# A change to a kernel

A Trainium2 kernel in raw Bass. Each change is traced through the code before it is run; then its result is given, and at the end why.

## The inputs

The reference program's inputs, by name, type and shape:

~~~text
x: float32 [6250, 256]
src: int32 [200000]
dst: int32 [200000]
edge_weight: float32 [200000]
L0_gnn_W1: float32 [256, 256]
L0_gnn_W2: float32 [256, 256]
L0_mix_wq: float32 [256, 256]
L0_mix_wk: float32 [256, 256]
L0_mix_wv: float32 [256, 256]
L0_mix_wo: float32 [256, 256]
L0_mix_bo: float32 [256]
L0_mix_ln_k_g: float32 [64]
L0_mix_ln_k_b: float32 [64]
L0_mix_ln_v_g: float32 [64]
L0_mix_ln_v_b: float32 [64]
L0_ffn_gate_w: float32 [256, 16]
L0_ffn_gate_b: float32 [16]
L0_ffn_w1: float32 [16, 256, 512]
L0_ffn_b1: float32 [16, 512]
L0_ffn_w2: float32 [16, 512, 256]
L0_ffn_b2: float32 [16, 256]
L0_ffn_gamma: float32 [256]
L0_ffn_beta: float32 [256]
~~~

## The kernel

This version passes the check below. Parts that the changes do not touch are left out, as marked.

~~~python
from contextlib import ExitStack
import concourse.bass as bass
from concourse import mybir
F32 = mybir.dt.float32
I32 = mybir.dt.int32
U32 = mybir.dt.uint32
ALU = mybir.AluOpType
ACT = mybir.ActivationFunctionType
AX = mybir.AxisListType
P = 128
N = 6250
D = 256
E = 200000
T = -(-N // P)
NP = T * P
HD = 64
H2 = 2 * D // HD
CG = 8
GB = 4
NG = -(-E // (P * CG * GB)) * GB
NCH = NG * CG
EP = NCH * P
NI = NG // GB
X = 16
FF = 512
ST = (2 * NP) // P + X - 1
SLOTS = ST * P
RW = D + 4
NONE = 2 * NP
EPS = 1e-5
STEPS = 2 * NG * T
CT = 7
NC = T // CT
assert NC * CT == T
assert NI == T and T % 2 == 1 and ST % 2 == 1
DG = NG // 2
class Links:
    def __init__(self, eng, sem):
        self.eng, self.sem, self.at, self.n = eng, sem, 0, 0
    def link(self, ins):
        ins.then_inc(self.sem, 1)
        self.n += 1
        self.eng.wait_ge(self.sem, self.at + self.n)
    def post(self, ins):
        ins.then_inc(self.sem, 1)
        self.n += 1
    def until(self, back):
        self.eng.wait_ge(self.sem, self.at + (self.n - back))
    def turn(self, i, per):
        self.at = self.base + i * per
        self.n = 0
    def enter(self):
        self.base = self.at + self.n
    def leave(self, turns, per):
        assert self.n == per, self.n
        self.at, self.n = self.base + turns * per, 0
def in_pairs(eng, n, tile):
    for b in range(2):
        tile(b, b, 0)
    with eng.Fori(1, n // 2) as j:
        for b in range(2):
            tile(j * 2 + b, b, j)
    tile(n - 1, 0, n // 2)
def wait_from(eng, sem, value):
    if not isinstance(value, int) or value > 0:
        eng.wait_ge(sem, value)
def gps_layer(nc, x, src_t, dst_t, dst_g, wt_t, w1t, gw2, wq, wkv_t, wo_t, bo, kv_g, kv_b,
              gate_w, gate_b, w1, b1_t, w2, b2, gamma, beta, out):
    with ExitStack() as ctx:
        def sb(name, shape, dt=F32):
            return ctx.enter_context(nc.sbuf_tensor(name, shape, dt))
        def sem(name):
            return ctx.enter_context(nc.semaphore(name))
        def dram(name, shape, dt=F32):
            return nc.dram_tensor(name, shape, dt, kind="Internal").ap()
        sums = ctx.enter_context(nc.psum_tensor("sums", [P, 1024], F32))
        bank = [ctx.enter_context(nc.psum_tensor(f"bank{n}", [P, 512], F32)) for n in range(1, 7)]
# ... lines 78 to 80 left out
        base_d = dram("base_d", [NP, D])
        x1_d = dram("x1_d", [NP, D])
        y_d = dram("y_d", [NP, D])
        sched_d = dram("sched_d", [NG, 2], I32)
        ys_d = dram("ys_d", [SLOTS, RW])
        eo_d = dram("eo_d", [2 * NP, D])
        srcs = sb("srcs", [P, NCH + GB * CG], I32)
        dsti = sb("dsti", [P, NCH], I32)
        dstf = sb("dstf", [P, NCH])
# ... lines 90 to 123 left out
        hot = [sb(f"hot{k}", [P, P]) for k in range(CG)]
        scr = sb("scr", [P, 64])
        scr_a = sb("scr_a", [P, 3])
        hot2 = [sb(f"osum{b}", [P, D])[:] for b in range(2)]
# ... lines 128 to 139 left out
        rsa = sb("rsa", [P, T])
        def whole(b):
            return gath[b][:, :, :].rearrange("p c d -> p (c d)")
        we1 = [whole(b)[:, 0:2 * FF].rearrange("p (a f) -> p a f", a=2) for b in range(2)]
        we2 = [whole(b)[:, 2 * FF - 0:2 * FF + 4 * D].rearrange("p (a f) -> p a f", a=4) for b in range(2)]
        hT = [whole(2 + b)[:, 0:512].rearrange("p (a f) -> p a f", a=4) for b in range(2)]
        eo = [whole(2 + b)[:, 512:512 + D] for b in range(2)]
        be2 = [whole(2 + b)[:, 768:768 + D] for b in range(2)]
        ys = [whole(2 + b)[:, 1024:1024 + RW] for b in range(2)]
        be1 = [sb(f"be1{b}", [P, 4]) for b in range(2)]
        yk = [whole(b)[:, 0:2 * RW].rearrange("p (k w) -> p k w", k=2) for b in range(2)]
        cy = [[whole(b)[:, 512 + n * D:512 + (n + 1) * D] for n in range(6)] for b in range(2)]
        blank = sb("blank", [P, RW])
        plc = sb("plc", [P, T, 2, 4])
        eplc = [sb(f"eplc{b}", [P, 1], I32) for b in range(2)]
        pidx = [sb(f"pidx{b}", [P, 2], I32) for b in range(2)]
        n_r = T * X
        def rt(n, m=n_r):
            return acc[:, n * n_r:n * n_r + m]
        lg = sb("lg", [P, n_r])
        mx = [sb(f"mx{k}", [P, T]) for k in range(2)]
        ix = [sb(f"ix{k}", [P, T]) for k in range(2)]
        pw = [sb(f"pw{k}", [P, T]) for k in range(2)]
        pos = sb("pos", [P, T, 2], I32)
        posf = sb("posf", [P, T, 2])
        iota_x = sb("iota_x", [P, X])
        tok = sb("tok", [P, T, 4])
        crs = [sb(f"crs{b}", [P, 3]) for b in range(2)]
        cmv = [sb(f"cmv{b}", [P, 2]) for b in range(2)]
        nt_i = sb("nt_i", [P, X], I32)
        nt_f = sb("nt_f", [P, 3, X])
        eid = sb("eid", [1, ST], I32)
        s_wt = sem("s_wt"); s_pool = sem("s_pool"); s_pc = sem("s_pc"); s_dve = sem("s_dve")
        s_x = [sem(f"s_x{c}") for c in range(NC)]; s_xv = sem("s_xv"); s_xs = sem("s_xs")
        s_xn = sem("s_xn"); s_xst = sem("s_xst"); s_m_var = sem("s_m_var"); s_m_sd = sem("s_m_sd")
        s_sch = sem("s_sch"); s_sch_st = sem("s_sch_st"); s_sch_ld = sem("s_sch_ld"); s_tab = sem("s_tab")
        s_g = [sem(f"s_g{b}") for b in range(GB)]; s_gdone = sem("s_gdone")
        s_oh = [sem(f"s_oh{k}") for k in range(CG)]
        s_used = [sem(f"s_used{k}") for k in range(CG)]
# ... lines 179 to 183 left out
        s_w = sem("s_w"); s_wc = sem("s_wc")
        s_d_o = sem("s_d_o"); s_d_tp = sem("s_d_tp"); s_d_oT = sem("s_d_oT"); s_d_mm = sem("s_d_mm")
        s_d_ld = [sem(f"s_d_ld{b}") for b in range(2)]; s_d_x1 = sem("s_d_x1"); s_d_y = sem("s_d_y")
        s_d_st = [sem(f"s_d_st{b}") for b in range(2)]
        s_d_yt = sem("s_d_yt"); s_d_yT = sem("s_d_yT"); s_d_lg = sem("s_d_lg"); s_d_lgc = sem("s_d_lgc")
        s_r_mask = sem("s_r_mask"); s_r_mm = sem("s_r_mm"); s_r_pos = sem("s_r_pos"); s_zero = sem("s_zero")
        s_zs = sem("s_zs"); s_exp = sem("s_exp"); s_x1_st = sem("s_x1_st")
        s_y_ld = [sem(f"s_y_ld{b}") for b in range(2)]; s_sc = [sem(f"s_sc{b}") for b in range(2)]; s_pi = sem("s_pi")
        s_e_w1 = [sem(f"s_e_w1{b}") for b in range(2)]; s_e_w2 = [sem(f"s_e_w2{b}") for b in range(2)]
        s_e_x = [sem(f"s_e_x{b}") for b in range(2)]; s_e_x_free = sem("s_e_x_free"); s_e_p = sem("s_e_p")
        s_e_tp = sem("s_e_tp"); s_e_yT = sem("s_e_yT"); s_eid = sem("s_eid"); s_pd = sem("s_pd")
        s_e_h = sem("s_e_h"); s_e_hT = sem("s_e_hT"); s_e_o = sem("s_e_o"); s_e_ev = sem("s_e_ev")
        s_e_st = [sem(f"s_e_st{b}") for b in range(2)]
        s_f_ld = [sem(f"s_f_ld{b}") for b in range(2)]; s_f_xb = sem("s_f_xb"); s_f_ln = sem("s_f_ln")
        s_f_var = sem("s_f_var"); s_f_sd = sem("s_f_sd")
        s_f_out = sem("s_f_out"); s_f_st = [sem(f"s_f_st{b}") for b in range(2)]
        def group_steps(eng, g):
            row = bass.ds(g, 1)
            return (eng.value_load(tab[0:1, row, 0], min_val=0, max_val=STEPS),
                    eng.value_load(tab[0:1, row, 1], min_val=1, max_val=STEPS),
                    eng.value_load(tab[0:1, row, 2], min_val=0, max_val=STEPS + T))
        def tile_of(step, shift):
            return nc.s_assert_within(step + shift - STEPS, 0, T - 1,
                                      skip_runtime_bounds_check_because="it is a tile number")
        def rows(t, i):
            return t[bass.ds(i * P, P), :]
        consts = [(srcs[:, 0:NCH], src_t), (srcs[:, NCH:NCH + GB * CG], src_t[:, 0:GB * CG]), (dsti[:], dst_t), (wts[:], wt_t),
                  (wkv[:], wkv_t.rearrange("(a p) n -> p a n", p=P)),
                  (w1t_s[:], w1t.rearrange("(a p) n -> p a n", p=P)),
# ... lines 213 to 220 left out
        CONST = 16 * len(consts)
        block = ctx.enter_context(nc.Block())
        @block.sync
        def _(sp):
            sp.dma_start(dgr[:], dst_g).then_inc(s_sch_ld, 16)
            def block_rows(t, c):
                return t[bass.ds(c * (CT * P), CT * P), :].rearrange("(q p) d -> p q d", p=P)
            def block_sb(c):
                return acc[:, bass.ds(c * (CT * D), CT * D)].rearrange("p (q d) -> p q d", d=D)
# ... lines 230 to 243 left out
            sp.wait_ge(s_xst, 16 * NC)
            sp.dma_start(xno[0][:], rows(xn_d, 0)).then_inc(s_m_ld, 16)
            with sp.Fori(1, T) as i:
                sp.wait_ge(s_m_tp, i)
                sp.dma_start(xno[0][:], rows(xn_d, i)).then_inc(s_m_ld, 16)
            sp.wait_ge(s_acc, 1)
            sp.dma_start(h1_d.rearrange("(t p) d -> p t d", p=P),
                         acc[:].rearrange("p (t d) -> p t d", d=D)).then_inc(s_h1, 16)
            sp.wait_ge(s_m_tp, T)
            sp.dma_start(xno[0][:], rows(xn_d, 0)).then_inc(s_m_ld, 16)
            sp.dma_start(xin[0][:], rows(x, 0)).then_inc(s_m_ld, 16)
            with sp.Fori(1, T) as i:
                sp.wait_ge(s_m_tp, i + T)
                sp.dma_start(xno[0][:], rows(xn_d, i)).then_inc(s_m_ld, 16)
                sp.wait_ge(s_b_out, i)
                sp.dma_start(rows(base_d, i - 1), res[0][:]).then_inc(s_b_st, 16)
                sp.dma_start(xin[0][:], rows(x, i)).then_inc(s_m_ld, 16)
            sp.wait_ge(s_b_out, T)
            sp.dma_start(base_d[(T - 1) * P:NP, :], res[0][:]).then_inc(s_b_st, 16)
            sp.wait_ge(s_b_st, 16 * T)
            def d_load(i, b):
                sp.dma_start(xin[b][:], rows(base_d, i)).then_inc(s_d_ld[b], 16)
            d_load(0, 0)
            d_load(1, 1)
# ... lines 268 to 274 left out
            with sp.Fori(0, T // 2) as j:
                for b in range(2):
                    sp.wait_ge(s_d_y, j * 2 + b + 1)
                    sp.dma_start(rows(y_d, j * 2 + b), xno[b][:]).then_inc(s_d_st[b], 16)
            sp.wait_ge(s_d_y, T)
            sp.dma_start(rows(y_d, T - 1), xno[0][:]).then_inc(s_d_st[0], 16)
            sp.wait_ge(s_d_ld[1], 16 * (T // 2 + 1))
            sp.wait_ge(s_d_st[0], 16 * (T // 2 + 1))
            sp.wait_ge(s_d_st[1], 16 * (T // 2))
            def y_load(i, b):
                for k in range(2):
                    sp.dma_start(yk[b][:, k, 0:D], rows(y_d, i)).then_inc(s_y_ld[b], 16)
            y_load(0, 0)
            y_load(1, 1)
            with sp.Fori(0, T // 2) as j:
                for b in range(2):
                    sp.wait_ge(s_sc[b], j * 32 + 32)
                    y_load(j * 2 + 2 if b == 0 else (j * 2 + 3) % T, b)
            sp.wait_ge(s_sc[0], 32 * (T // 2 + 1))
            sp.wait_ge(s_y_ld[1], 32 * (T // 2 + 1))
            sp.wait_ge(s_eid, 1)
            def expert(i):
                return sp.value_load(eid[0:1, bass.ds(i, 1)], min_val=0, max_val=X - 1)
            def x_load(i, b):
                sp.dma_start(ys[b], rows(ys_d, i)).then_inc(s_e_x[b], 16)
            def w1_load(e, b):
                sp.dma_start(we1[b], w1[bass.ds(e, 1), :, :].rearrange("o (a p) f -> p (o a) f", p=P)
                             ).then_inc(s_e_w1[b], 16)
                sp.dma_start(be1[b][:], b1_t[bass.ds(e, 1), :, :].rearrange("o p a -> p (o a)")
                             ).then_inc(s_e_w1[b], 16)
            def w2_load(e, b):
                sp.dma_start(we2[b], w2[bass.ds(e, 1), :, :].rearrange("o (a p) f -> p (o a) f", p=P)
                             ).then_inc(s_e_w2[b], 16)
                sp.dma_start(be2[b], b2[bass.ds(e, 1), :].rearrange("o d -> (o d)").partition_broadcast(P)
                             ).then_inc(s_e_w2[b], 16)
            for b in range(2):
                e = expert(b)
                x_load(b, b)
                w1_load(e, b)
                w2_load(e, b)
            def e_turn(i, b):
                e = expert(i + 2)
                sp.wait_ge(s_e_x_free, i + 1)
                x_load(i + 2, b)
                sp.wait_ge(s_e_hT, i + 1)
                w1_load(e, b)
                sp.wait_ge(s_e_ev, i + 1)
                w2_load(e, b)
            with sp.Fori(0, ST // 2 - 1) as j:
                for b in range(2):
                    e_turn(j * 2 + b, b)
            e_turn(ST - 3, 0)
            sp.wait_ge(s_e_st[0], 16 * (ST // 2 + 1))
            sp.wait_ge(s_e_st[1], 16 * (ST // 2))
            def f_load(i, b):
                for n, t in enumerate((rows(y_d, i), rows(eo_d, i), rows(eo_d, i + T), rows(x1_d, i))):
                    sp.dma_start(cy[b][n], t).then_inc(s_f_ld[b], 16)
            f_load(0, 0)
            f_load(1, 1)
            def f_turn(i, b, nxt):
                sp.wait_ge(s_f_out, i + 1)
                sp.dma_start(rows(out, i), cy[b][5]).then_inc(s_f_st[b], 16)
                if nxt is not None:
                    f_load(nxt, b)
            with sp.Fori(0, T // 2) as j:
                for b in range(2):
                    f_turn(j * 2 + b, b, j * 2 + 2 if b == 0 else (j * 2 + 3) % T)
            f_turn(T - 1, 0, None)
            sp.wait_ge(s_f_ld[1], 64 * (T // 2 + 1))
            sp.wait_ge(s_f_st[0], 16 * (T // 2 + 1))
            sp.wait_ge(s_f_st[1], 16 * (T // 2))
        @block.gpsimd
        def _(pool):
            pool.iota(iota_n[:], [[1, NP]], base=0, channel_multiplier=0,
                      allow_small_or_imprecise_dtypes=True).then_inc(s_pool, 1)
            pool.iota(tok[:], [[P, T], [0, 4]], base=0, channel_multiplier=1,
                      allow_small_or_imprecise_dtypes=True).then_inc(s_pool, 1)
            pool.memset(ident[:], 0.0).then_inc(s_pc, 1)
            pool.memset(tri[:], 0.0).then_inc(s_pc, 1)
            pool.memset(ones[:], 1.0).then_inc(s_pool, 1)
# ... lines 355 to 364 left out
            for layer in range(2):
                if layer:
                    pool.wait_ge(s_h1, 16)
                table = xn_d if layer == 0 else h1_d
                with pool.Fori(0, NI) as i:
                    for b in range(GB):
                        g = i * GB + b
                        pool.wait_ge(s_gdone, g + 1 + NG * layer)
                        pool.nop(nofuse=True)
# ... lines 374 to 377 left out
            pool.wait_ge(s_r_pos, 1)
            pool.wait_ge(s_zs, 16 * -(-ST // 16))
            def scatter(i, b, n):
                pool.wait_ge(s_y_ld[b], n * 32 + 32)
                pool.tensor_copy(pidx[b][:], pos[:, bass.ds(i, 1), :].rearrange("p o k -> p (o k)")
                                 ).then_inc(s_pi, 1)
                pool.tensor_copy(yk[b][:, :, D:RW], plc[:, bass.ds(i, 1), :, :].rearrange("p o k w -> p (o k) w")
                                 ).then_inc(s_pi, 1)
                pool.wait_ge(s_pi, i * 2 + 2)
                pool.nop(nofuse=True)
                for k in range(2):
                    pool.indirect_dma_start(ys_d, bass.IndirectOffsetOnAxis(ap=pidx[b][:, k:k + 1], axis=0),
                                            yk[b][:, k, :], None).then_inc(s_sc[b], 16)
            with pool.Fori(0, T // 2) as j:
                for b in range(2):
                    scatter(j * 2 + b, b, j)
            scatter(T - 1, 0, T // 2)
            def e_scatter(i, b, n):
                pool.wait_ge(s_e_ev, i + 1)
                pool.nop(nofuse=True)
                pool.indirect_dma_start(eo_d, bass.IndirectOffsetOnAxis(ap=eplc[b][:], axis=0), eo[b], None,
                                        bounds_check=NONE - 1, oob_is_err=False).then_inc(s_e_st[b], 16)
            in_pairs(pool, ST, e_scatter)
            def c_tile(i, b, n):
                pool.wait_ge(s_f_ld[b], n * 64 + 64)
                pool.tensor_tensor(cy[b][4], cy[b][3], bet[:], ALU.add).then_inc(s_f_xb, 1)
                pool.wait_ge(s_f_xb, i + 1)
                wait_from(pool, s_f_st[b], n * 16)
                pool.wait_ge(s_f_ln, i + 1)
                pool.tensor_tensor(cy[b][5], cy[b][4], cy[b][2], ALU.add).then_inc(s_f_out, 1)
            in_pairs(pool, T, c_tile)
        @block.scalar
        def _(act):
            for dst, s in consts:
                act.dma_start(dst, s).then_inc(s_wt, 16)
            for c in range(NC):
                act.wait_ge(s_xv, c + 1)
                a = sda[:, c * CT:(c + 1) * CT]
                act.activation(a, a, ACT.Sqrt).then_inc(s_xs, 1)
            def sum_group(i, b, layer):
                before, after, shift = group_steps(act, i * GB + b + NG * layer)
                with act.Fori(before, after) as step:
                    t = tile_of(step, shift)
                    act.wait_ge(s_mm, step + 1)
                    act.activation(acc[:, bass.ds(t * D, D)], sums[:, bass.ds(step % 2 * 512, D)], ACT.Copy
                                   ).then_inc(s_ev, 1)
                act.wait_ge(s_gdone, i * GB + (b + GB + NG * layer))
                act.activation(gidx[b][:], srcs[:, bass.ds((i * GB + (b + GB)) * CG, CG)], ACT.Copy
                               ).then_inc(s_gdone, 1)
            def xn_turned(i, layer):
                act.wait_ge(s_m_tp, i + 1 + T * layer)
                if layer == 1:
                    act.wait_ge(s_m_mm, i + T)
                act.activation(xT[0][:], bank[1][:, 0:D].rearrange("p (a q) -> p a q", a=2), ACT.Copy
                               ).then_inc(s_m_xT, 1)
            def squares(i):
                act.wait_ge(s_m_mm, i + 1)
                act.activation(sq[:], bank[2][:], ACT.Square).then_inc(s_m_sq, 1)
            def roots(i):
                act.wait_ge(s_m_var, i + 1)
                act.activation(r8[:, 1, :], r8[:, 0, :], ACT.Sqrt).then_inc(s_m_sd, 1)
            act.wait_ge(s_pool, 6)
            act.wait_ge(s_wt, CONST)
            for b in range(GB):
                act.activation(gidx[b][:], srcs[:, b * CG:(b + 1) * CG], ACT.Copy).then_inc(s_gdone, 1)
            act.wait_ge(s_tab, 1)
            for layer in range(2):
                with act.Fori(0, NI) as i:
                    for b in range(GB):
# ... lines 447 to 451 left out
                        if b == 1 and layer == 0:
                            roots(i)
                act.activation(scr_a[:, 1 + layer:2 + layer], ones[:, 0:1], ACT.Copy).then_inc(s_acc, 1)
            def take(i, b):
                wait_from(act, s_d_tp, i - 1)
                act.activation(hot2[b], acc[:, bass.ds(i * D, D)], ACT.Copy).then_inc(s_d_o, 1)
            def sums_tile(i, b, n):
                if not isinstance(i, int) or i < T - 1:
                    take(i + 1, 1 - b)
                act.wait_ge(s_d_tp, i + 1)
                wait_from(act, s_d_mm, i - 1)
                act.activation(xT[b][:], bank[b][:, 0:D].rearrange("p (a q) -> p a q", a=2), ACT.Copy
                               ).then_inc(s_d_oT, 1)
            def y_tile(i, b, n):
                act.wait_ge(s_d_yt, i + 1)
                wait_from(act, s_d_lg, i - 1)
                act.activation(yT[b][:], bank[4 + b][:, 0:D].rearrange("p (a q) -> p a q", a=2), ACT.Copy
                               ).then_inc(s_d_yT, 1)
            take(0, 0)
            in_pairs(act, T, sums_tile)
            act.wait_ge(s_xv, NC + 1)
            act.activation(sda[:], sda[:], ACT.Sqrt).then_inc(s_xs, 1)
            in_pairs(act, T, y_tile)
            act.wait_ge(s_pd, 1)
            act.activation(pw[1][:], pw[1][:], ACT.Exp).then_inc(s_exp, 1)
            def e_tile(i, b, n):
                if not isinstance(i, int) or i < ST - 1:
                    turned(i + 1, 1 - b)
                act.wait_ge(s_e_h, i + 1)
                wait_from(act, s_e_o, i - 1)
                for f in range(4):
                    ins = act.activation(hT[b][:, f, :], bank[2 + b][:, f * P:(f + 1) * P], ACT.Relu,
                                         bias=be1[b][:, f:f + 1])
                ins.then_inc(s_e_hT, 1)
            def turned(i, b):
                act.wait_ge(s_e_tp, i + 1)
                act.activation(yT[b][:], bank[b][:, 0:D].rearrange("p (a q) -> p a q", a=2), ACT.Copy
                               ).then_inc(s_e_yT, 1)
            turned(0, 0)
            in_pairs(act, ST, e_tile)
            def root(i, b, n):
                act.wait_ge(s_f_var, i + 1)
                act.activation(crs[b][:, 1:2], crs[b][:, 0:1], ACT.Sqrt).then_inc(s_f_sd, 1)
            in_pairs(act, T, root)
        @block.tensor
        def _(pe):
            def transpose(ps, row_tile, signal):
                for a in range(2):
                    ins = pe.transpose(ps[:, a * P:(a + 1) * P], row_tile[:, a * P:(a + 1) * P], ident[:])
                ins.then_inc(signal, 1)
            pe.wait_ge(s_wt, CONST)
            pe.wait_ge(s_pool, 6)
            for i in range(2):
# ... lines 505 to 513 left out
            def kv_proj(i):
                pe.wait_ge(s_m_ld, i * 16 + 16)
                transpose(bank[1], xno[0], s_m_tp)
                pe.wait_ge(s_m_xT, i + 1)
                for a in range(2):
                    ins = pe.matmul(bank[2][:], xT[0][:, a, :], wkv[:, a, :], start=a == 0, stop=a == 1)
                ins.then_inc(s_m_mm, 1)
            def kv_sum(i, m):
                pe.wait_ge(s_m_kvn, i + 1)
                for p in range(2):
                    ins = pe.matmul(bank[3][:, p * P:(p + 1) * P], kvn[0:m, D + p * P:D + (p + 1) * P],
                                    kvn[0:m, p * P:(p + 1) * P], start=False, stop=False, skip_group_check=True)
                ins.then_inc(s_m_acc, 1)
            def base_rows(i):
                pe.wait_ge(s_m_ld, i * 32 + (16 * T + 32))
                transpose(bank[1], xno[0], s_m_tp)
                pe.wait_ge(s_m_xT, i + 1 + T)
                wait_from(pe, s_b_out, i)
                for a in range(2):
                    ins = pe.matmul(bank[2][:, 0:D], xT[0][:, a, :], mixm[:, a, :], start=a == 0, stop=a == 1)
                ins.then_inc(s_m_mm, 1)
            def sum_group(i, b, layer):
                before, after, shift = group_steps(pe, i * GB + b + NG * layer)
                with pe.Fori(before, after) as step:
# ... lines 538 to 546 left out
                    pe.matmul(out, ident[:], acc[:, bass.ds(t * D, D)], start=False, stop=True
                              ).then_inc(s_mm, 1)
            def edge_turn(i, layer, last):
                for b in range(GB):
                    sum_group(i, b, layer)
                    if b == 0:
                        if layer == 0:
                            kv_proj(i)
                        else:
                            base_rows(i)
                    if b == 3 and layer == 0:
                        kv_sum(i, N - (T - 1) * P if last else P)
# ... lines 559 to 575 left out
            def sums_mm(i, b):
                pe.wait_ge(s_d_oT, i + 1)
                wait_from(pe, s_d_x1, i - 1)
                for a in range(2):
                    ins = pe.matmul(bank[2 + b][:, 0:D], xT[b][:, a, :], w12[:, a, :], start=a == 0, stop=a == 1)
                ins.then_inc(s_d_mm, 1)
            def sums_tile(i, b, n):
                pe.wait_ge(s_d_o, i + 1)
                transpose(bank[b], hot2[b], s_d_tp)
                if not isinstance(i, int) or i > 0:
                    sums_mm(i - 1, 1 - b)
            def gate_mm(i, b):
                pe.wait_ge(s_d_yT, i + 1)
                wait_from(pe, s_d_lgc, i - 1)
                for a in range(2):
                    ins = pe.matmul(bank[6 + b][:, 0:X], yT[b][:, a, :], gw[:, a, :], start=a == 0, stop=a == 1)
                ins.then_inc(s_d_lg, 1)
            def y_tile(i, b, n):
                pe.wait_ge(s_d_y, i + 1)
                transpose(bank[4 + b], xno[b], s_d_yt)
                if not isinstance(i, int) or i > 0:
                    gate_mm(i - 1, 1 - b)
# ... lines 598 to 608 left out
            def turn_rows(i, b, n):
                pe.wait_ge(s_e_x[b], n * 16 + 16)
                transpose(bank[b], ys[b], s_e_tp)
            def out_mm(i, b, n):
                pe.wait_ge(s_e_w2[b], n * 32 + 32)
                pe.wait_ge(s_e_hT, i + 1)
                wait_from(pe, s_e_ev, i - 1)
                for f in range(4):
                    ins = pe.matmul(bank[4 + b][:, 0:D], hT[b][:, f, :], we2[b][:, f, :], start=f == 0,
                                    stop=f == 3)
                ins.then_inc(s_e_o, 1)
            def e_tile(i, b, n):
                if not isinstance(i, int) or i < ST - 1:
                    turn_rows(i + 1, 1 - b, n + b)
                pe.wait_ge(s_e_w1[b], n * 32 + 32)
                pe.wait_ge(s_e_yT, i + 1)
                for f in range(4):
                    for a in range(2):
                        ins = pe.matmul(bank[2 + b][:, f * P:(f + 1) * P], we1[b][:, a, f * P:(f + 1) * P],
                                        yT[b][:, a, :], start=a == 0, stop=a == 1)
                ins.then_inc(s_e_h, 1)
                if not isinstance(i, int) or i > 0:
                    out_mm(i - 1, 1 - b, n + b - 1)
# ... lines 632 to 635 left out
        def _(dve):
# ... lines 637 to 639 left out
            def mark(signal):
                c = next(marks)
                dve.memset(scr[:, c:c + 1], 0.0).then_inc(signal, 1)
            def stats(t, src):
                link(dve.bn_stats(st6[:], src))
                dve.nop(nofuse=True)
                link(dve.bn_aggr(mv[:], st6[:]))
                link(dve.tensor_copy(mva[:, t, :] if isinstance(t, int) else
                                     mva[:, bass.ds(t, 1), :].rearrange("p o m -> p (o m)"), mv[:]))
            def col(a, t):
                return a[:, t:t + 1] if isinstance(t, int) else a[:, bass.ds(t, 1)]
            def mean(t):
                return mva[:, t, 0:1] if isinstance(t, int) else mva[:, bass.ds(t, 1), 0]
            def normed(dst, src, t):
                return dve.tensor_scalar(dst, src, mean(t), col(rsa, t), ALU.subtract, ALU.mult)
            def deviations(t0, n, ready, rooted, at):
                dve.tensor_scalar(sda[:, t0:t0 + n], mva[:, t0:t0 + n, 1], EPS, None, ALU.add).then_inc(ready, 1)
                dve.wait_ge(rooted, at)
                link(dve.reciprocal(rsa[:, t0:t0 + n], sda[:, t0:t0 + n]))
            dve.wait_ge(s_sch_ld, 16)
            link(dve.tensor_reduce(mnmx[:, :, 0], dgr[:], AX.X, ALU.min))
            link(dve.tensor_reduce(mnmx[:, :, 1], dgr[:], AX.X, ALU.max))
            dve.tensor_scalar(tiles[:], mnmx[:], 7, None, ALU.arith_shift_right).then_inc(s_sch, 1)
            for c in range(NC):
                dve.wait_ge(s_x[c], 16)
# ... lines 665 to 708 left out
            def hot_group(i, b, layer):
                g = i * GB + b
                before, after, shift = group_steps(dve, g + NG * layer)
                with dve.Fori(before, after) as step:
                    t = tile_of(step, shift)
                    for k in range(CG):
                        c = g * CG + k
                        dve.wait_ge(s_used[k], step + 1)
                        dve.tensor_scalar(hot[k][:], iota_n[:, bass.ds(t * P, P)], dstf[:, bass.ds(c, 1)],
                                          wts[:, bass.ds(c, 1)], ALU.is_equal, ALU.mult).then_inc(s_oh[k], 1)
            def kv_vars(i):
                dve.wait_ge(s_m_sq, i + 1)
                link(dve.tensor_reduce(r8[:, 0, :], sq[:].rearrange("p (h c) -> p h c", c=HD), AX.X, ALU.add))
                dve.tensor_scalar(r8[:, 0, :], r8[:, 0, :], 1.0 / HD, EPS, ALU.mult, ALU.add).then_inc(s_m_var, 1)
            def kv_norm(i):
                dve.wait_ge(s_m_sd, i + 1)
                link(dve.reciprocal(r8[:, 1, :], r8[:, 1, :]))
                wait_from(dve, s_m_acc, i)
                link(dve.tensor_tensor(kvn[:].rearrange("p (h c) -> p h c", c=HD),
                                       bank[2][:].rearrange("p (h c) -> p h c", c=HD),
                                       r8[:, 1, :].unsqueeze(2).broadcast_to([P, H2, HD]), ALU.mult))
                link(dve.tensor_tensor(kvn[:], kvn[:], kvg[:], ALU.mult))
                dve.tensor_tensor(kvn[:], kvn[:], kvb[:], ALU.add).then_inc(s_m_kvn, 1)
            def base_add(i):
                dve.wait_ge(s_m_mm, i + (1 + T))
                dve.wait_ge(s_m_ld, i * 32 + (16 * T + 32))
                if not isinstance(i, int):
                    dve.wait_ge(s_b_st, i * 16)
                link(dve.tensor_tensor(res[0][:], bank[2][:, 0:D], xin[0][:], ALU.add))
                dve.tensor_tensor(res[0][:], res[0][:], bo_s[:], ALU.add).then_inc(s_b_out, 1)
            def edge_turn(i, layer):
                for b in range(GB):
                    hot_group(i, b, layer)
                    if layer == 0 and b == 1:
                        kv_vars(i)
                    if layer == 0 and b == 2:
                        kv_norm(i)
                    if layer == 1 and b == 1:
                        base_add(i)
# ... lines 748 to 769 left out
            edge_turn(0, 1)
            own.enter()
            with dve.Fori(1, NI) as i:
                own.turn(i - 1, 1)
                edge_turn(i, 1)
            own.leave(NI - 1, 1)
            dve.wait_ge(s_gdone, GB + 2 * NG)
            dve.wait_ge(s_b_st, 16 * T)
            def x1_tile(i, b, n):
                dve.wait_ge(s_d_mm, i + 1)
                dve.wait_ge(s_d_ld[b], n * 16 + 16)
                link(dve.tensor_tensor(res[b][:], bank[2 + b][:, 0:D], xin[b][:], ALU.add))
                dve.tensor_copy(acc[:, bass.ds(i * D, D)], res[b][:]).then_inc(s_d_x1, 1)
                stats(i, res[b][:])
            own.enter()
            with dve.Fori(0, T // 2) as j:
                own.turn(j, 8)
                for b in range(2):
                    x1_tile(j * 2 + b, b, j)
            own.leave(T // 2, 8)
            x1_tile(T - 1, 0, T // 2)
            deviations(0, T, s_xv, s_xs, NC + 1)
            def y_tile(i, b):
                normed(xno[b][:], acc[:, bass.ds(i * D, D)], i).then_inc(s_d_y, 1)
            def logits(i, b):
                dve.wait_ge(s_d_lg, i + 1)
                dve.tensor_tensor(lg[:, bass.ds(i * X, X)], bank[6 + b][:, 0:X], gb[:], ALU.add
                                  ).then_inc(s_d_lgc, 1)
            for b in range(2):
                y_tile(b, b)
            with dve.Fori(1, T // 2) as j:
                for b in range(2):
                    logits(j * 2 + b - 2, b)
                    dve.wait_ge(s_d_st[b], j * 16)
                    y_tile(j * 2 + b, b)
            logits(T - 3, 0)
            dve.wait_ge(s_d_st[0], 16 * (T // 2))
            y_tile(T - 1, 0)
            logits(T - 2, 1)
            logits(T - 1, 0)
            dve.wait_ge(s_x1_st, 16)
            dve.wait_ge(s_d_lgc, T)
            def v3(ap):
                return ap.rearrange("p (t e) -> p t e", e=X)
            def per_t(ap):
                return ap.unsqueeze(2).broadcast_to([P, T, X])
            def per_e(ap):
                return ap.unsqueeze(1).broadcast_to([P, T, X])
            link(dve.tensor_copy(iota_x[:], iota_n[:, 0:X]))
            cur = lg[:]
            for k in range(2):
                link(dve.tensor_reduce(mx[k][:], v3(cur), AX.X, ALU.max))
                link(dve.tensor_tensor(v3(rt(1)), v3(cur), per_t(mx[k][:]), ALU.not_equal))
                link(dve.tensor_scalar(rt(1), rt(1), float(X), None, ALU.mult))
                link(dve.tensor_tensor(v3(rt(1)), v3(rt(1)), per_e(iota_x[:]), ALU.add))
                link(dve.tensor_reduce(ix[k][:], v3(rt(1)), AX.X, ALU.min))
                link(dve.tensor_tensor(v3(rt(2 + k)), per_e(iota_x[:]), per_t(ix[k][:]), ALU.is_equal))
                if k == 0:
                    link(dve.tensor_scalar(rt(4), rt(2), -3.0e38, None, ALU.mult))
                    link(dve.tensor_scalar(rt(5), rt(2), -1.0, 1.0, ALU.mult, ALU.add))
                    link(dve.tensor_tensor(rt(5), rt(5), lg[:], ALU.mult))
# ... lines 831 to 850 left out
            link(dve.tensor_tensor(v3(rt(8)), v3(rt(8)), rt(11).rearrange("p (e t) -> p t e", t=T), ALU.add))
            link(dve.tensor_scalar(nt_f[:, 2, :], nt_f[:, 2, :], float(P), None, ALU.mult))
            link(dve.tensor_tensor(v3(rt(8)), v3(rt(8)), per_e(nt_f[:, 2, :]), ALU.add))
            for k in range(2):
# ... lines 855 to 857 left out
            for k in range(2):
                link(dve.tensor_scalar(plc[:, :, k, :], tok[:], float(k * NP), None, ALU.add))
            mark(s_r_pos)
            sel = acc[0:1, 0:ST * X].rearrange("o (i e) -> o i e", e=X)
            link(dve.tensor_tensor(sel, iota_n[0:1, 0:ST].unsqueeze(2).broadcast_to([1, ST, X]),
                                   nt_f[0:1, 1, :].unsqueeze(1).broadcast_to([1, ST, X]), ALU.is_ge))
            link(dve.tensor_reduce(cnt[:, 0:ST], sel, AX.X, ALU.add))
            dve.tensor_scalar(eid[:], cnt[:, 0:ST], float(X - 1), None, ALU.min).then_inc(s_eid, 1)
            dve.tensor_tensor(pw[1][:], mx[1][:], mx[0][:], ALU.subtract).then_inc(s_pd, 1)
            dve.wait_ge(s_exp, 1)
            link(dve.tensor_scalar(pw[0][:], pw[1][:], 1.0, None, ALU.add))
            link(dve.reciprocal(pw[0][:], pw[0][:]))
            link(dve.tensor_tensor(pw[1][:], pw[1][:], pw[0][:], ALU.mult))
            def e_tile(i, b, n):
                dve.wait_ge(s_e_x[b], n * 16 + 16)
                wait_from(dve, s_e_st[b], n * 16)
                dve.tensor_copy(eplc[b][:], ys[b][:, D:D + 1]).then_inc(s_e_p, 1)
                dve.wait_ge(s_e_tp, i + 1)
                dve.wait_ge(s_e_p, i + 1)
                dve.memset(scr[:, 60 + b:61 + b], 0.0).then_inc(s_e_x_free, 1)
                dve.wait_ge(s_e_o, i + 1)
                dve.wait_ge(s_e_x_free, i + 1)
                dve.tensor_tensor(eo[b], bank[4 + b][:, 0:D], be2[b], ALU.add).then_inc(s_e_ev, 1)
            in_pairs(dve, ST, e_tile)
            def c_tile(i, b, n):
                first = not isinstance(i, int) or i < T
                second = not isinstance(i, int) or i > 0
                c, q = cy[b], cy[1 - b]
                if first:
                    dve.wait_ge(s_f_ld[b], n * 64 + 64)
                    own.post(dve.scalar_tensor_tensor(out=c[0], in0=c[1], scalar=col(pw[0], i), in1=c[0],
                                                      op0=ALU.mult, op1=ALU.add))
                if second:
                    dve.wait_ge(s_f_sd, i)
                    own.post(dve.reciprocal(crs[1 - b][:, 2:3], crs[1 - b][:, 1:2]))
                if first:
                    own.until(1 if second else 0)
                    own.post(dve.scalar_tensor_tensor(out=c[0], in0=c[2], scalar=col(pw[1], i), in1=c[0],
                                                      op0=ALU.mult, op1=ALU.add))
                if second:
                    own.until(1 if first else 0)
                    own.post(dve.tensor_scalar(q[1], q[0], cmv[1 - b][:, 0:1], crs[1 - b][:, 2:3],
                                               ALU.subtract, ALU.mult))
                if first:
                    own.until(1 if second else 0)
                    own.post(dve.bn_stats(st6[:], c[0]))
                if second:
                    own.until(1 if first else 0)
                    dve.tensor_tensor(q[2], q[1], gam[:], ALU.mult).then_inc(s_f_ln, 1)
                if first:
                    own.until(0)
                    dve.nop(nofuse=True)
                    link(dve.bn_aggr(cmv[b][:], st6[:]))
                    dve.tensor_scalar(crs[b][:, 0:1], cmv[b][:, 1:2], EPS, None, ALU.add).then_inc(s_f_var, 1)
            c_tile(0, 0, 0)
            c_tile(1, 1, 0)
            own.enter()
            with dve.Fori(1, T // 2) as j:
                own.turn(j - 1, 12)
                for b in range(2):
                    c_tile(j * 2 + b, b, j)
            own.leave(T // 2 - 1, 12)
            c_tile(T - 1, 0, T // 2)
            c_tile(T, 1, 0)
def kernel(**inputs):
    import numpy as np
    import concourse.bacc as bacc
    from concourse.bass_utils import run_bass_kernel_spmd as run
    def pad(a, value):
        return np.concatenate([np.asarray(a), np.full((EP - E,), value, np.asarray(a).dtype)])
    def columns(a):
        return np.ascontiguousarray(a.reshape(NCH, P).T)
    f = {k: np.asarray(v) for k, v in inputs.items()}
    dst = pad(f["dst"], N - 1)
    arrays = {
        "x": np.concatenate([f["x"], np.zeros((NP - N, D), np.float32)]),
        "src_t": columns(pad(f["src"], 0)),
        "dst_t": columns(dst),
        "dst_g": dst.reshape(DG, 2, P * CG),
        "wt_t": columns(pad(f["edge_weight"], 0)),
        "w1t": f["L0_gnn_W1"].T,
        "gw2": f["L0_gnn_W2"],
        "wq": f["L0_mix_wq"],
        "wkv_t": np.concatenate([f["L0_mix_wk"], f["L0_mix_wv"]]).T,
        "wo_t": f["L0_mix_wo"].T,
        "bo": f["L0_mix_bo"],
        "kv_g": np.concatenate([f["L0_mix_ln_k_g"]] * 4 + [f["L0_mix_ln_v_g"]] * 4),
        "kv_b": np.concatenate([f["L0_mix_ln_k_b"]] * 4 + [f["L0_mix_ln_v_b"]] * 4),
        "gate_w": f["L0_ffn_gate_w"],
        "gate_b": f["L0_ffn_gate_b"],
        "w1": f["L0_ffn_w1"],
        "b1_t": f["L0_ffn_b1"].reshape(X, FF // P, P).transpose(0, 2, 1),
        "w2": f["L0_ffn_w2"],
        "b2": f["L0_ffn_b2"],
        "gamma": f["L0_ffn_gamma"],
        "beta": f["L0_ffn_beta"],
    }
    nc = bacc.Bacc("TRN2", target_bir_lowering=False, num_devices=1)
    given, args = {}, []
    for name, a in arrays.items():
        a = np.ascontiguousarray(a)
        given[f"in_{name}"] = a
        args.append(nc.dram_tensor(f"in_{name}", a.shape, mybir.dt.from_np(a.dtype), kind="ExternalInput").ap())
    args.append(nc.dram_tensor("out_rows", (NP, D), F32, kind="ExternalOutput").ap())
    gps_layer(nc, *args)
    r = run(nc, [given], core_ids=[0])
    return r.results[0]["out_rows"][:N]
~~~

## The check

Each version is built for the chip and then run in the instruction-level simulator with its race detector on. The run must end, and the outputs must be finite and agree with the reference within bounds. A version can fail by a data race, a semaphore race, a deadlock, NaN or inf, wrong values, a read of memory that it has not written, or a refusal by the build. The simulator fills memory that was never written with NaN and refuses most reads of bytes that still belong to an earlier tile.

## Change 1, to the kernel above

~~~diff
--- before.py
+++ after.py
@@ -61,6 +61,14 @@
         for b in range(2):
             tile(j * 2 + b, b, j)
     tile(n - 1, 0, n // 2)
+def in_turns(eng, n, slots, tile):
+    for b in range(slots):
+        tile(b, b, 0)
+    with eng.Fori(1, n // slots) as j:
+        for b in range(slots):
+            tile(j * slots + b, b, j)
+    for i in range(n // slots * slots, n):
+        tile(i, i % slots, i // slots)
 def wait_from(eng, sem, value):
     if not isinstance(value, int) or value > 0:
         eng.wait_ge(sem, value)
@@ -148,9 +156,11 @@
         ys = [whole(2 + b)[:, 1024:1024 + RW] for b in range(2)]
         be1 = [sb(f"be1{b}", [P, 4]) for b in range(2)]
         yk = [whole(b)[:, 0:2 * RW].rearrange("p (k w) -> p k w", k=2) for b in range(2)]
-        cy = [[whole(b)[:, 512 + n * D:512 + (n + 1) * D] for n in range(6)] for b in range(2)]
+        FS = GB
+        cy = [[whole(b)[:, n * D:(n + 1) * D] for n in range(6)] for b in range(FS)]
         blank = sb("blank", [P, RW])
         plc = sb("plc", [P, T, 2, 4])
+        places = sb("places", [P, ST])
         eplc = [sb(f"eplc{b}", [P, 1], I32) for b in range(2)]
         pidx = [sb(f"pidx{b}", [P, 2], I32) for b in range(2)]
         n_r = T * X
@@ -164,8 +174,8 @@
         posf = sb("posf", [P, T, 2])
         iota_x = sb("iota_x", [P, X])
         tok = sb("tok", [P, T, 4])
-        crs = [sb(f"crs{b}", [P, 3]) for b in range(2)]
-        cmv = [sb(f"cmv{b}", [P, 2]) for b in range(2)]
+        crs = [sb(f"crs{b}", [P, 3]) for b in range(GB)]
+        cmv = [sb(f"cmv{b}", [P, 2]) for b in range(GB)]
         nt_i = sb("nt_i", [P, X], I32)
         nt_f = sb("nt_f", [P, 3, X])
         eid = sb("eid", [1, ST], I32)
@@ -190,13 +200,13 @@
         s_zs = sem("s_zs"); s_exp = sem("s_exp"); s_x1_st = sem("s_x1_st")
         s_y_ld = [sem(f"s_y_ld{b}") for b in range(2)]; s_sc = [sem(f"s_sc{b}") for b in range(2)]; s_pi = sem("s_pi")
         s_e_w1 = [sem(f"s_e_w1{b}") for b in range(2)]; s_e_w2 = [sem(f"s_e_w2{b}") for b in range(2)]
-        s_e_x = [sem(f"s_e_x{b}") for b in range(2)]; s_e_x_free = sem("s_e_x_free"); s_e_p = sem("s_e_p")
+        s_e_x = [sem(f"s_e_x{b}") for b in range(2)];
         s_e_tp = sem("s_e_tp"); s_e_yT = sem("s_e_yT"); s_eid = sem("s_eid"); s_pd = sem("s_pd")
         s_e_h = sem("s_e_h"); s_e_hT = sem("s_e_hT"); s_e_o = sem("s_e_o"); s_e_ev = sem("s_e_ev")
         s_e_st = [sem(f"s_e_st{b}") for b in range(2)]
-        s_f_ld = [sem(f"s_f_ld{b}") for b in range(2)]; s_f_xb = sem("s_f_xb"); s_f_ln = sem("s_f_ln")
+        s_f_ld = [sem(f"s_f_ld{b}") for b in range(GB)]; s_f_xb = sem("s_f_xb"); s_f_ln = sem("s_f_ln")
         s_f_var = sem("s_f_var"); s_f_sd = sem("s_f_sd")
-        s_f_out = sem("s_f_out"); s_f_st = [sem(f"s_f_st{b}") for b in range(2)]
+        s_f_out = sem("s_f_out"); s_f_st = [sem(f"s_f_st{b}") for b in range(GB)]
         def group_steps(eng, g):
             row = bass.ds(g, 1)
             return (eng.value_load(tab[0:1, row, 0], min_val=0, max_val=STEPS),
@@ -308,41 +318,39 @@
                 sp.dma_start(be2[b], b2[bass.ds(e, 1), :].rearrange("o d -> (o d)").partition_broadcast(P)
                              ).then_inc(s_e_w2[b], 16)
             for b in range(2):
-                e = expert(b)
                 x_load(b, b)
-                w1_load(e, b)
-                w2_load(e, b)
+                w1_load(expert(b), b)
+            w2_load(expert(0), 0)
             def e_turn(i, b):
-                e = expert(i + 2)
-                sp.wait_ge(s_e_x_free, i + 1)
-                x_load(i + 2, b)
-                sp.wait_ge(s_e_hT, i + 1)
-                w1_load(e, b)
-                sp.wait_ge(s_e_ev, i + 1)
-                w2_load(e, b)
-            with sp.Fori(0, ST // 2 - 1) as j:
+                last = isinstance(i, int) and i + 2 >= ST
+                e2 = expert(i + 1)
+                if not last:
+                    e1 = expert(i + 2)
+                    sp.wait_ge(s_e_yT, i + 1)
+                    x_load(i + 2, b)
+                    sp.wait_ge(s_e_hT, i + 1)
+                    w1_load(e1, b)
+                wait_from(sp, s_e_ev, i)
+                w2_load(e2, 1 - b)
+            e_turn(0, 0)
+            e_turn(1, 1)
+            with sp.Fori(1, ST // 2 - 1) as j:
                 for b in range(2):
                     e_turn(j * 2 + b, b)
             e_turn(ST - 3, 0)
+            e_turn(ST - 2, 1)
             sp.wait_ge(s_e_st[0], 16 * (ST // 2 + 1))
             sp.wait_ge(s_e_st[1], 16 * (ST // 2))
-            def f_load(i, b):
-                for n, t in enumerate((rows(y_d, i), rows(eo_d, i), rows(eo_d, i + T), rows(x1_d, i))):
-                    sp.dma_start(cy[b][n], t).then_inc(s_f_ld[b], 16)
-            f_load(0, 0)
-            f_load(1, 1)
-            def f_turn(i, b, nxt):
-                sp.wait_ge(s_f_out, i + 1)
-                sp.dma_start(rows(out, i), cy[b][5]).then_inc(s_f_st[b], 16)
-                if nxt is not None:
-                    f_load(nxt, b)
-            with sp.Fori(0, T // 2) as j:
-                for b in range(2):
-                    f_turn(j * 2 + b, b, j * 2 + 2 if b == 0 else (j * 2 + 3) % T)
-            f_turn(T - 1, 0, None)
-            sp.wait_ge(s_f_ld[1], 64 * (T // 2 + 1))
-            sp.wait_ge(s_f_st[0], 16 * (T // 2 + 1))
-            sp.wait_ge(s_f_st[1], 16 * (T // 2))
+            ekn = eo_d.rearrange("(k n) d -> n k d", k=2)
+            def f_load(i, b, n):
+                wait_from(sp, s_f_out, i - (FS - 1))
+                sp.dma_start(cy[b][0], rows(y_d, i)).then_inc(s_f_ld[b], 16)
+                sp.dma_start(whole(b)[:, D:3 * D].rearrange("p (k d) -> p k d", k=2),
+                             ekn[bass.ds(i * P, P), :, :]).then_inc(s_f_ld[b], 16)
+                sp.dma_start(cy[b][3], rows(x1_d, i)).then_inc(s_f_ld[b], 16)
+            in_turns(sp, T, FS, f_load)
+            for b in range(FS):
+                sp.wait_ge(s_f_st[b], 16 * len(range(b, T, FS)))
         @block.gpsimd
         def _(pool):
             pool.iota(iota_n[:], [[1, NP]], base=0, channel_multiplier=0,
@@ -399,13 +407,13 @@
                                         bounds_check=NONE - 1, oob_is_err=False).then_inc(s_e_st[b], 16)
             in_pairs(pool, ST, e_scatter)
             def c_tile(i, b, n):
-                pool.wait_ge(s_f_ld[b], n * 64 + 64)
+                pool.wait_ge(s_f_ld[b], n * 48 + 48)
                 pool.tensor_tensor(cy[b][4], cy[b][3], bet[:], ALU.add).then_inc(s_f_xb, 1)
                 pool.wait_ge(s_f_xb, i + 1)
                 wait_from(pool, s_f_st[b], n * 16)
                 pool.wait_ge(s_f_ln, i + 1)
                 pool.tensor_tensor(cy[b][5], cy[b][4], cy[b][2], ALU.add).then_inc(s_f_out, 1)
-            in_pairs(pool, T, c_tile)
+            in_turns(pool, T, FS, c_tile)
         @block.scalar
         def _(act):
             for dst, s in consts:
@@ -485,6 +493,7 @@
                 ins.then_inc(s_e_hT, 1)
             def turned(i, b):
                 act.wait_ge(s_e_tp, i + 1)
+                act.activation(places[:, bass.ds(i, 1)], ys[b][:, D:D + 1], ACT.Copy)
                 act.activation(yT[b][:], bank[b][:, 0:D].rearrange("p (a q) -> p a q", a=2), ACT.Copy
                                ).then_inc(s_e_yT, 1)
             turned(0, 0)
@@ -492,7 +501,13 @@
             def root(i, b, n):
                 act.wait_ge(s_f_var, i + 1)
                 act.activation(crs[b][:, 1:2], crs[b][:, 0:1], ACT.Sqrt).then_inc(s_f_sd, 1)
-            in_pairs(act, T, root)
+                if not isinstance(i, int) or i > 0:
+                    store(i - 1, (b - 1) % FS)
+            def store(i, b):
+                act.wait_ge(s_f_out, i + 1)
+                act.dma_start(rows(out, i), cy[b][5]).then_inc(s_f_st[b], 16)
+            in_turns(act, T, FS, root)
+            store(T - 1, (T - 1) % FS)
         @block.tensor
         def _(pe):
             def transpose(ps, row_tile, signal):
@@ -790,6 +805,7 @@
             x1_tile(T - 1, 0, T // 2)
             deviations(0, T, s_xv, s_xs, NC + 1)
             def y_tile(i, b):
+                wait_from(dve, s_d_yt, i - 1)
                 normed(xno[b][:], acc[:, bass.ds(i * D, D)], i).then_inc(s_d_y, 1)
             def logits(i, b):
                 dve.wait_ge(s_d_lg, i + 1)
@@ -799,14 +815,13 @@
                 y_tile(b, b)
             with dve.Fori(1, T // 2) as j:
                 for b in range(2):
-                    logits(j * 2 + b - 2, b)
                     dve.wait_ge(s_d_st[b], j * 16)
                     y_tile(j * 2 + b, b)
-            logits(T - 3, 0)
+                    logits(j * 2 + b - 2, b)
             dve.wait_ge(s_d_st[0], 16 * (T // 2))
             y_tile(T - 1, 0)
-            logits(T - 2, 1)
-            logits(T - 1, 0)
+            for i in range(T - 3, T):
+                logits(i, i % 2)
             dve.wait_ge(s_x1_st, 16)
             dve.wait_ge(s_d_lgc, T)
             def v3(ap):
@@ -869,34 +884,31 @@
             link(dve.reciprocal(pw[0][:], pw[0][:]))
             link(dve.tensor_tensor(pw[1][:], pw[1][:], pw[0][:], ALU.mult))
             def e_tile(i, b, n):
-                dve.wait_ge(s_e_x[b], n * 16 + 16)
                 wait_from(dve, s_e_st[b], n * 16)
-                dve.tensor_copy(eplc[b][:], ys[b][:, D:D + 1]).then_inc(s_e_p, 1)
-                dve.wait_ge(s_e_tp, i + 1)
-                dve.wait_ge(s_e_p, i + 1)
-                dve.memset(scr[:, 60 + b:61 + b], 0.0).then_inc(s_e_x_free, 1)
+                dve.wait_ge(s_e_yT, i + 1)
+                dve.tensor_copy(eplc[b][:], places[:, bass.ds(i, 1)])
                 dve.wait_ge(s_e_o, i + 1)
-                dve.wait_ge(s_e_x_free, i + 1)
                 dve.tensor_tensor(eo[b], bank[4 + b][:, 0:D], be2[b], ALU.add).then_inc(s_e_ev, 1)
             in_pairs(dve, ST, e_tile)
             def c_tile(i, b, n):
                 first = not isinstance(i, int) or i < T
                 second = not isinstance(i, int) or i > 0
-                c, q = cy[b], cy[1 - b]
+                p = (b - 1) % FS
+                c, q = cy[b], cy[p]
                 if first:
-                    dve.wait_ge(s_f_ld[b], n * 64 + 64)
+                    dve.wait_ge(s_f_ld[b], n * 48 + 48)
                     own.post(dve.scalar_tensor_tensor(out=c[0], in0=c[1], scalar=col(pw[0], i), in1=c[0],
                                                       op0=ALU.mult, op1=ALU.add))
                 if second:
                     dve.wait_ge(s_f_sd, i)
-                    own.post(dve.reciprocal(crs[1 - b][:, 2:3], crs[1 - b][:, 1:2]))
+                    own.post(dve.reciprocal(crs[p][:, 2:3], crs[p][:, 1:2]))
                 if first:
                     own.until(1 if second else 0)
                     own.post(dve.scalar_tensor_tensor(out=c[0], in0=c[2], scalar=col(pw[1], i), in1=c[0],
                                                       op0=ALU.mult, op1=ALU.add))
                 if second:
                     own.until(1 if first else 0)
-                    own.post(dve.tensor_scalar(q[1], q[0], cmv[1 - b][:, 0:1], crs[1 - b][:, 2:3],
+                    own.post(dve.tensor_scalar(q[1], q[0], cmv[p][:, 0:1], crs[p][:, 2:3],
                                                ALU.subtract, ALU.mult))
                 if first:
                     own.until(1 if second else 0)
@@ -909,16 +921,16 @@
                     dve.nop(nofuse=True)
                     link(dve.bn_aggr(cmv[b][:], st6[:]))
                     dve.tensor_scalar(crs[b][:, 0:1], cmv[b][:, 1:2], EPS, None, ALU.add).then_inc(s_f_var, 1)
-            c_tile(0, 0, 0)
-            c_tile(1, 1, 0)
+            for i in range(FS):
+                c_tile(i, i, 0)
             own.enter()
-            with dve.Fori(1, T // 2) as j:
-                own.turn(j - 1, 12)
-                for b in range(2):
-                    c_tile(j * 2 + b, b, j)
-            own.leave(T // 2 - 1, 12)
-            c_tile(T - 1, 0, T // 2)
-            c_tile(T, 1, 0)
+            with dve.Fori(1, T // FS) as j:
+                own.turn(j - 1, 6 * FS)
+                for b in range(FS):
+                    c_tile(j * FS + b, b, j)
+            own.leave(T // FS - 1, 6 * FS)
+            for i in range(T // FS * FS, T + 1):
+                c_tile(i, i % FS, i // FS)
 def kernel(**inputs):
     import numpy as np
     import concourse.bacc as bacc
~~~

### Trace

1. Hunks in order.
 - New `in_turns` with `slots` turns.
 - `cy` moves to columns `0:1536` of `whole(0..3)`, `FS = GB = 4`; new `places` [128, 113].
 - `crs`, `cmv` get four slots.
 - `s_e_x_free`, `s_e_p` go; `s_f_ld`, `s_f_st` become four each.
 - Sync: `w2_load` is issued one tile ahead; `x_load` waits on `s_e_yT`; `f_load` has three DMAs; the output stores leave this queue.
 - Pool `c_tile`: count 48, four slots.
 - ACT: `turned` writes `places`; `root` now also issues `store`.
 - DVE: `y_tile` gains a wait on `s_d_yt`, `logits` comes after it; `e_tile` reads `places`; `c_tile` has four slots.

2. Constants: T = 49, NG = 196, ST = 98 + 15 = 113. `in_turns(T, 4)` gives tiles 0..3, then j = 1..11 for tiles 4..47, then tile 48 with slot 0 and n = 12. All 49 occur once.

3. Are the widths legal? Four `gath` tiles are indexed by the passing views `whole(2 + b)`, and `we2` reaches column 1024 + 1024 = 2048. The new `cy` ends at 1536, so it fits. `places` adds 452 bytes per partition and the four extra small tiles add 40. The total cannot be formed, and the growth is small.

4. Sync expert loop. The prefix loads x and w1 for tiles 0 and 1, and w2 for tile 0. Turn 0 waits `s_e_yT` >= 1, loads x(2), waits `s_e_hT` >= 1, loads w1(2), then w2(1) into slot 1, which has had no expert tile yet. Turn 1 waits yT 2 and hT 2, loads x(3), w1(3), waits `s_e_ev` >= 1, loads w2(2) in slot 0. The `Fori(1, 55)` covers turns 2..109; then 110 loads x, w1 of 112 and w2(111); 111 has `last` true and loads w2(112) into slot 0 after ev >= 111. `expert` reaches index 112 of 113. Counts for slot 0 are 57 loads each and for slot 1 56.

5. Does w2(i+1) overwrite something live? Slot `1 - b` last served tile i-1. `s_e_ev` >= i comes from the DVE add that reads `be2` and follows `s_e_o`, hence after `out_mm(i-1)` read `we2`. That wait closes it. The same chain means that the PE wait `n * 32 + 32` for tile i-1 had passed before new increments start.

6. Can the new order lock? Turn i needs hT(i). ACT `e_tile(i)` needs `turned(i+1)`, so x(i+1), loaded in turn i-1. It needs h(i), so w1(i) from turn i-2, and `s_e_o` >= i-1, so w2(i-2) from turn i-3. The later wait ev >= i needs `out_mm(i-1)`, placed in PE `e_tile(i)` after h(i), with w2(i-1) from turn i-2. At i = 1 that is the prefix's w2(0). Every need points to an earlier turn.

7. Who writes `places` before the DVE reads it? `act.activation(places[:, bass.ds(i, 1)], ys[b][:, D:D + 1], ACT.Copy)` carries no increment; the next activation increments `s_e_yT`. The Trainium skill's PSUM page calls the ScalarE and VectorE queues strict FIFO, and its VectorE page says that the next Vector op, if it is held, does not start until the pipe empties. The PE consumer of `hT` also depends on four activations with the increment on the last. DVE waits `s_e_yT` >= i+1, so column i is ready. `ys[b]` was filled: ACT waits `s_e_tp`, whose transpose waited `s_e_x`. `turned` runs for 0..112, all inside the tile.

8. Does removing the `s_e_x_free` wait expose `ys`? Its readers are now the transpose and two ACT steps' first one. `s_e_yT` >= i+1 follows both. The DVE no longer reads `ys`, so the lost wait `s_e_x` on DVE guards nothing.

9. `eplc[b]` is written without an increment and read by the indirect DMA. The pool waits `s_e_ev` >= i+1, raised by the later `tensor_tensor` on the same in-order DVE, itself after a wait for `s_e_o`. The overwrite waits `s_e_st[b]` >= n*16, so tile i-2's scatter is complete. Does the cast lose the index? Values are at most NONE = 12544, exact in fp32, and the final copy is to int32. No index is damaged.

10. Transition to the last phase. Slots 2 and 3 now cover `hT`, `eo`, `be2`, `ys`. Sync waits for 57 and 56 scatters; each follows ev(i), which follows all PE and ACT use of that tile. Reads of `eo` by DMA are in `s_e_st` itself. The four first loads are ordered.

11. `f_load`: `ekn` has element (n, k) at row k*6272 + n; with n = i*128 that gives `rows(eo_d, i)` and `rows(eo_d, i + T)`, landing in D:2D and 2D:3D, which are `cy[b][1]` and `cy[b][2]`. The partition is dim 0 on the SBUF side. Three DMAs make 48; tile 4 waits `s_f_out` >= 1, tile 5 >= 2, tile 48 >= 45. That is tile i-4 finished by the pool, after its `s_f_ln`, so all reads of cy 0..3 are over and both waiters passed the previous 48-multiple. No mixed increment can meet a wait.

12. Store. `root(i)` waits var(i), does the root, then stores i-1 after `s_f_out` >= i. Static tile 0 skips; dynamic b = 0 uses slot 3 and row 4j-1; tile 48 stores 47 in slot 3; the end stores 48 in slot 0. Pool tile 4 waits `s_f_st[0]` >= 16 before rewriting `cy[0][5]`. Sync ends on 16*13 for slot 0 and 16*12 for the rest: 13 + 36 = 49.

13. Cycle through ACT? Store i-1 needs ln(i-1), made in DVE `c_tile(i)` before var(i), which root(i) already waited for. Pool tile i-1 needs only the store of i-5, issued in root(i-4). DVE `c_tile(i+1)` needs sd(i), raised before the store wait. No circle appears. DVE tile 49 waits sd 49, raised by root(48), and lets the last pool add run.

14. `own` counts: a full tile posts two scalar ops, reciprocal, `tensor_scalar`, `bn_stats` and the linked `bn_aggr`: 6, so 24 per turn, 11 turns. `leave(11, 24)` agrees. Tiles 48 and 49 follow with slots 0 and 1, p = 3 and 0. `crs[p]` and `cmv[p]` were written by tile i-1. `st6` is rewritten only after the linked `bn_aggr`.

15. Reordered y and logits. Overwriting `xno[b]` in `y_tile(i)` needs transpose i-2: `s_d_yt` >= i-1 is exactly it, together with `s_d_st[b]` >= j*16. Tile 2 waits 1; tile 48 waits 47. Logits run 0..45 in the loop, then 46, 47, 48 with slots 0, 1, 0. PE `gate_mm(i-1)` waits lgc >= i-2, supplied after DVE `y_tile(i-1)`; DVE `logits(i-2)` waits lg from PE `y_tile(i-1)`. Each side is satisfied by earlier work, and `gate_mm(i)` cannot write a gate bank before its previous read.

16. The partly hidden `sum_group` is not touched, nor is a deciding line hidden. Operands are legal: the ACT DMA is HWDGE, SBUF to DRAM, and Pool touches no PSUM. The riskiest new access is the unsignalled `places`/`eplc` pair, covered by `s_e_yT` and `s_e_ev` on in-order engines. The forecast is a pass, with remaining doubt on how completion of those unsignalled writes is judged.

Verdict before the run: it passes the check (chance of passing: 86 in 100).

### Result

The version passed the check.

## Why change 1 passed

A near version failed with a data race:

~~~text
RaceCondition: Single-core race (core 0)
WRITE(xno0) without proper synchronization with prior op READ(xno0) which is PE instruction #5091, but this WRITE is only synchronized with PE instructions through #5090.
Prior Instruction I-3660 :  PE Matmult wait:S[s_d_y]>=1 out=[dt.float32@bank4_set:[[512, 128], [1, 128]]] in=[dt.float32@ident_set:[[128, 128], [1, 128]], dt.float32@xno0_set:[[256, 128], [1, 128]]] start_tensor_calc=True stop_tensor_calc=True is_transpose=True tile_size=(128, 128) tile_position=(0, 0) 
[cut]
~~~

From that version to this one:

~~~diff
--- before.py
+++ after.py
@@ -806,4 +806,5 @@
             deviations(0, T, s_xv, s_xs, NC + 1)
             def y_tile(i, b):
+                wait_from(dve, s_d_yt, i - 1)
                 normed(xno[b][:], acc[:, bass.ds(i * D, D)], i).then_inc(s_d_y, 1)
             def logits(i, b):
~~~

The riskiest place is the DVE rewriting `xno[b]` while PE may still be transposing the tile two before. In the kernel before the change, `logits(j * 2 + b - 2, b)` came first. Its `dve.wait_ge(s_d_lg, i + 1)` is met by the gate matmul of tile i-2, which PE issues after that tile's transpose. The change puts `y_tile` first, so for tile 2 this cover comes too late, and `s_d_st[b]` covers only the DMA's read. From tile 3 on, the `logits(i - 3)` before it still covers the read, since PE issues that gate matmul after transpose i-2.

The added `wait_from(dve, s_d_yt, i - 1)` restores the order. `s_d_yt` rises once per tile, on the second of its two transposes, so i-1 means tiles 0 to i-2 are done. Tile 2 waits for 1 and tile 48 for 47; tiles 0 and 1 need no such wait.

The near version lacks just that line. Its message names a write of `xno0` against PE #5091, a Matmult with `is_transpose=True` that waits `S[s_d_y]>=1` and writes `bank4`. That is tile 0's transpose. The message does not print the writing instruction; by the code it is `y_tile(2, 0)`, the next write of `xno[0]` and the only one left without cover. The rule, from the message and the code, is that a write needs a wait that covers the other engine's earlier read. The skill also requires explicit cross-engine synchronisation.

The trace in hindsight. The forecast was right. Step 15 decided it: it matches the new wait with transpose i-2 and recounts to 1 for tile 2 and 47 for tile 48. Its counts hold, but step 16 is wrong to say that no deciding line is hidden: the width of `gath`, on which step 3 rests, is.

Step 3 rests on a left-out line: `we2` shows 2048 columns for slots 0 and 1, but on slots 2 and 3 the printed views reach only 1284, while `cy` needs 1536. The declaration of `gath` is not printed; the pass settles the fit.

Step 7 takes completion of the unsignalled `places` write from FIFO order and a VectorE statement, without the page's warning on same-engine reads. The pass settles that doubt, and the one on `eplc`, for the checker only; neither was run on a chip.

To carry over. When a write is moved ahead of a consumer step on the same engine, list which other engine's reads that step's wait covered, and check that a wait before the write still covers each of them.
